# A change to a kernel

A Trainium2 kernel in raw Bass. Each change is traced through the code before it is run; then its result is given, and at the end why.

## The inputs

From the reference program:

~~~python
kernel_name = 'mk_flamingo_gated_d1_seqx_r4_d77ec5'
~~~

The reference program's inputs, by name, type and shape:

~~~text
x: float32 [4, 512, 512]
itok_BxS_13_99985: int32 [4, 512]
ctx_2048: float32 [4, 512, 512]
g_xattn: float32 [1]
g_ffn: float32 [1]
L0_ffn_w_gate: float32 [2048, 512]
L0_ffn_w_up: float32 [2048, 512]
L0_ffn_w_down: float32 [512, 2048]
~~~

## The kernel

This version passes the check below. Parts that the changes do not touch are left out, as marked.

~~~python
from contextlib import ExitStack
import concourse.bass as bass
from concourse import mybir
F32 = mybir.dt.float32
F32R = mybir.dt.float32r
BF16 = mybir.dt.bfloat16
I32 = mybir.dt.int32
I8 = mybir.dt.int8
ALU = mybir.AluOpType
ACT = mybir.ActivationFunctionType
AX_X = mybir.AxisListType.X
P = 128
T = 2048
D = 512
F = 2048
E = 4
NT = T // P
DC = D // P
# ... lines 19 to 22 left out
NI = NT + E - 1
# ... lines 24 to 26 left out
Q_EPS = 1e-5
QB = 128.0
MAGIC = 12582912.0
HAD_SCALE = float(F) ** -0.5
C_ID, C_H, C_TRI, C_ONE, C_IOTA = 0, P, 2 * P, 3 * P, 4 * P
C_TOK, C_ROW = 5 * P, 5 * P + NT
C_PART, C_N = 5 * P + 2 * NT, 5 * P + 2 * NT + 4
def ds(i, n=1):
    return bass.ds(i, n)
class Steps:
    def __init__(self, eng, sem, base=0):
        self.eng, self.sem, self.base, self.n = eng, sem, base, 0
    def did(self, ins):
        ins.then_inc(self.sem, 1)
        self.n += 1
        return self.n
    def wait(self, number=None):
        self.eng.wait_ge(self.sem, self.base + (self.n if number is None else number))
def gated_moe_bitnet_kernel(nc, x, ids, ctxt, wgate, wup, wdown, gates, consts, out):
    with ExitStack() as persistent:
        def sb(name, shape, dt, stack=persistent):
            return stack.enter_context(nc.sbuf_tensor(name, shape, dt))
        def sem(name):
            return persistent.enter_context(nc.semaphore(name))
        cst = sb("cst", [P, C_N], F32)
        ident = cst[:, C_ID:C_ID + P]
        had = cst[:, C_H:C_H + P]
        xs = sb("xs", [P, NT, D], F32)
        wq = sb("wq", [P, 3, DC * F], BF16)
        order = sb("order", [P, NT], I32)
        gate_in = sb("gate_in", [P, 2], F32)
        tanh_g = sb("tanh_g", [P, 2], F32)
        wabs = sb("wabs", [P, 4], F32)
        wsum = sb("wsum", [P, 3], F32)
        wmean = sb("wmean", [P, 3], F32)
        wscale = sb("wscale", [P, 3], F32)
        gate_c = sb("gate_c", [P, 1], F32)
        up_c = sb("up_c", [P, 1], F32)
        down_c = sb("down_c", [P, 1], F32)
        spacer = sb("spacer", [P, 1], F32)
        neg_half = sb("neg_half", [P, 1], F32)
        item_stats = sb("item_stats", [P, 2, 6], F32)
        item_mv = sb("item_mv", [P, 2, 2], F32)
        item_var = sb("item_var", [P, 2], F32)
        item_rstd = sb("item_rstd", [P, 2], F32)
        ffn_stats = sb("ffn_stats", [P, 2, 6], F32)
        ffn_mv = sb("ffn_mv", [P, 2, 2], F32)
        ffn_var = sb("ffn_var", [P, 2], F32)
# ... lines 75 to 80 stand in the diff
        xrec = sb("xrec", [P, 2], F32)
        xqs = sb("xqs", [P, 2], F32)
        gate_s = sb("gate_s", [P, 2], F32)
        up_s = sb("up_s", [P, NT], F32)
        early = ExitStack()
        stage = sb("stage", [P, 4, 4 * D], F32, early)
        ct_hi = sb("ct_hi", [P, E * DC, D], F32R, early)
        ct_lo = sb("ct_lo", [P, E * DC, D], F32R, early)
        scratch = sb("scratch", [P, 4, D], F32, early)
# ... lines 90 to 94 left out
        xT_hi = sb("xT_hi", [P, D], F32R, early)
        xT_lo = sb("xT_lo", [P, D], F32R, early)
        aT_hi = sb("aT_hi", [P, D], F32R, early)
        aT_lo = sb("aT_lo", [P, D], F32R, early)
        idt = sb("idt", [P, NT], I32, early)
        member = sb("member", [P, E, NT], F32, early)
        total = sb("total", [P, E * NT], F32, early)
        incl = sb("incl", [P, E * NT], F32, early)
        excl = sb("excl", [P, E * NT], F32, early)
# ... lines 104 to 127 left out
        late = ExitStack()
# ... lines 129 to 141 left out
        yamax = sb("yamax", [P, 2], F32, late)
        yrec = sb("yrec", [P, 2], F32, late)
        yqs = sb("yqs", [P, 2], F32, late)
        out_s = sb("out_s", [P, NT], F32, late)
        res = sb("res", [P, 2, D], F32, late)
        late.close()
        bank = [persistent.enter_context(nc.psum_tensor(f"bank{b}", [P, 512], F32)) for b in range(8)]
        ps_xT, ps_h, ps_aT, ps_y, ps_rank, ps_order, ps_wsum = (bank[b] for b in (0, 1, 2, 3, 4, 5, 6))
        ps_y_last = bank[4]
        ps_gate, ps_up, ps_mT, ps_had, ps_down = bank[0], (bank[1], bank[2]), (bank[3], bank[5]), bank[4], (bank[6], bank[7])
        end_had = (ps_had, ps_up[0])
        in_ids, in_small, in_gate = sem("in_ids"), sem("in_small"), sem("in_gate")
        in_slot = [sem(f"in_slot{c}") for c in range(4)]
        gathered = [sem(f"gathered{t}") for t in range(7)]
        dve_step, pool_step, act_step = sem("dve_step"), sem("pool_step"), sem("act_step")
        member_set, rank_done, picks_set, order_done, order_set = map(
            sem, ("member_set", "rank_done", "picks_set", "order_done", "order_set"))
        tables_set, tanh_done = sem("tables_set"), sem("tanh_done")
        ct_hi_set, ct_lo_set = sem("ct_hi_set"), sem("ct_lo_set")
        stats_set, rstd_set, xn_set = sem("stats_set"), sem("rstd_set"), sem("xn_set")
        xT_done, xT_hi_set, xT_lo_set = sem("xT_done"), sem("xT_hi_set"), sem("xT_lo_set")
        h_done, sil_set, act_set = sem("h_done"), sem("sil_set"), sem("act_set")
# ... lines 164 to 170 stand in the diff
        factor_c_set = sem("factor_c_set")
        pick_tile_set, row_picks_set = sem("pick_tile_set"), sem("row_picks_set")
        xrec_set, yamax_set, yrec_set = map(sem, ("xrec_set", "yamax_set", "yrec_set"))
        xqT_set = sem("xqT_set")
        gate_done, up_done, sg_set, prod_set = sem("gate_done"), sem("up_done"), sem("sg_set"), sem("prod_set")
        mixed_set, mT_done, mT_set = sem("mixed_set"), sem("mT_done"), sem("mT_set")
        had_done, y_set = sem("had_done"), sem("y_set")
        yqs_set, yround_set, yq_set, yq_end_set = map(
            sem, ("yqs_set", "yround_set", "yq_set", "yq_end_set"))
        down_done, res_set, sum_done = sem("down_done"), sem("res_set"), sem("sum_done")
        neg_had_set, yq_end_act = sem("neg_had_set"), sem("yq_end_act")
        yqT_set = [sem(f"yqT_set{m}") for m in range(NQ)]
        stored = [sem("stored0"), sem("stored1")]
        res_free = sem("res_free")
# ... lines 185 to 187 left out
        def _(sp):
            sp.dma_start(idt[:, :], ids).then_inc(in_ids, 16)
            sp.dma_start(cst[:, :], consts).then_inc(in_small, 16)
            sp.dma_start(gate_in[:, :], gates).then_inc(in_gate, 16)
            for e in range(E):
                sp.dma_start(stage[:, e, :], ctxt[:, e, :]).then_inc(in_slot[e], 16)
            for w in range(3):
                for c in range(4):
# ... lines 196 to 206 stand in the diff
            def turn_y(t, m):
                if t == NT - 2:
                    sp.wait_ge((yq_end_set, yq_end_act)[m // 2], m % 2 + 1)
                elif t == NT - 1:
                    sp.wait_ge((yq_end_set, yq_end_act)[m % 2], 2 + m // 2 + 1)
                else:
                    sp.wait_ge(yq_set, t * NQ + (m + 1))
                if t >= 1:
                    sp.wait_ge(down_done, (t - 1) * NQ + (m + 1))
                sp.dma_start_transpose(yqT[:, m, :, :], yq[:, t % 2, 512 * m:512 * (m + 1)]).then_inc(yqT_set[m], 16)
# ... lines 217 to 232 left out
        def _(pool):
# ... lines 234 to 238 left out
            def gather(t):
                pool.indirect_dma_start(out=xs[:, t, :], out_offset=None, in_=x,
                                        in_offset=bass.IndirectOffsetOnAxis(ap=order[:, t:t + 1], axis=0),
                                        bounds_check=T - 1).then_inc(gathered[min(t, 6)], 16)
            def item_scale(k, n):
                b = k % 2
                pool.wait_ge(stats_set, k + 1)
                nc.gpsimd.tensor_scalar(item_var[:, b:b + 1], item_mv[:, b, 1:2], 1.0, LN_EPS, ALU.mult,
                                        ALU.add).then_inc(pool_step, 1)
# ... lines 248 to 330 left out
        def _(pe):
            def f32_transposes(bank_, src, done):
                for c in range(4):
                    last = nc.tensor.transpose(bank_[:, c * P:(c + 1) * P], src(c), ident)
# ... lines 335 to 342 left out
            for half in range(2):
                pe.wait_ge(picks_set, 2 + half)
                for t in range(NT // 2 * half, NT // 2 * (half + 1)):
                    last = nc.tensor.matmul(ps_wsum[:, 0:2 * NT], pick_row[:, t, :],
# ... lines 347 to 356 left out
            def product(bank_, lhs_hi, lhs_lo, e, done):
                last = None
                for c in range(DC):
                    cols = slice(c * P, (c + 1) * P)
                    for n, (l, r) in enumerate(((lhs_hi, ct_hi), (lhs_hi, ct_lo), (lhs_lo, ct_hi))):
                        last = nc.tensor.matmul(bank_[:, :], l[:, cols], r[:, ds(e * DC + c), :],
                                                start=(c == 0 and n == 0), stop=(c == DC - 1 and n == 2))
                last.then_inc(done, 1)
            def x_transposes(k, b):
                pe.wait_ge(xn_set, k + 1)
                f32_transposes(ps_xT, lambda c: xn[:, b, c * P:(c + 1) * P], xT_done)
            def up_product(k, b, first=False):
                e = expert_of(k)
                pe.wait_ge(ct_hi_set, e + 1)
                pe.wait_ge(ct_lo_set, e + 1)
                pe.wait_ge(xT_hi_set, k + 1)
                pe.wait_ge(xT_lo_set, k + 1)
                if not first:
                    pe.wait_ge(act_set, k)
                product(ps_h, xT_hi[:, :], xT_lo[:, :], e, h_done)
            def a_transposes(k):
                pe.wait_ge(act_set, k + 1)
                f32_transposes(ps_aT, lambda c: act[:, c * P:(c + 1) * P], aT_done)
            def down_product(k, bank_=ps_y):
                e = expert_of(k)
                pe.wait_ge(aT_hi_set, k + 1)
                pe.wait_ge(aT_lo_set, k + 1)
                product(bank_, aT_hi[:, :], aT_lo[:, :], e, y_done)
            spin(24)
            pe.wait_ge(stats_set, 1)
            spin(5)
            x_transposes(0, 0)
            spin(6)
            pe.wait_ge(tables_set, 1)
            up_product(0, 0, first=True)
# ... lines 392 to 412 stand in the diff
                q = t * NQ + n
                if not (isinstance(q, int) and q == 0):
                    pe.wait_ge(sg_set, q)
                for c in range(DC):
                    last = nc.tensor.matmul(ps_gate[:, :], xqT[:, b, c, :],
                                            wq[:, 0, c * F + 512 * n:c * F + 512 * (n + 1)],
                                            start=(c == 0), stop=(c == DC - 1))
                last.then_inc(gate_done, 1)
                if not (isinstance(q, int) and q < 2):
                    pe.wait_ge(prod_set, q - 1)
                for c in range(DC):
                    last = nc.tensor.matmul(ps_up[n % 2][:, :], xqT[:, b, c, :],
                                            wq[:, 1, c * F + 512 * n:c * F + 512 * (n + 1)],
                                            start=(c == 0), stop=(c == DC - 1))
                last.then_inc(up_done, 1)
# ... lines 428 to 433 left out
            def hadamard(t, n, bank_):
                pe.wait_ge(mT_set, t * NQ + n + 1)
                for c in range(4):
                    last = nc.tensor.matmul(bank_[:, c * P:(c + 1) * P], mT[:, n % 2, c, :], had, start=True, stop=True)
                last.then_inc(had_done, 1)
            def down_product_int(t, b, m):
                pe.wait_ge(yqT_set[m], t * 16 + 16)
                for g in range(4):
                    block_ = (m + 2) % NQ * 4 + g
                    last = nc.tensor.matmul(ps_down[b][:, :], yqT[:, m, g, :], wq[:, 2, block_ * D:(block_ + 1) * D],
                                            start=(m == 0 and g == 0), stop=(m == 3 and g == 3))
                last.then_inc(down_done, 1)
            def body(t, b, gu=True, had_=True, down=True, down_last=True):
                for n in range(NQ):
                    y_quarter, t_down, b_down = (down, t - 3, 1 - b) if n == 3 else (down_last, t - 4, b)
                    m = (n - 3) % NQ
                    if had_:
# ... lines 451 to 457 stand in the diff
                        if not (isinstance(q, int) and q == 0):
                            pe.wait_ge(y_set, q)
                        hadamard(t - 2, n, ps_had)
                    if y_quarter:
                        if m == 0 and not (isinstance(t, int) and t < 5):
                            pe.wait_ge(res_set, t - 4)
                        down_product_int(t_down, b_down, m)
# ... lines 465 to 468 left out
            def last_hadamard(p):
# ... lines 470 to 474 left out
                for c in range(4):
                    nc.tensor.matmul(end_had[p % 2][:, c * P:(c + 1) * P], mT[:, upper, c, :], had, start=True, stop=False)
                    last = nc.tensor.matmul(end_had[p % 2][:, c * P:(c + 1) * P], mT[:, lower, c, :],
                                            had if p % 2 else neg_had[:, :], start=False, stop=True)
                last.then_inc(had_done, 1)
            def drain():
                Z, A, B, C = NT - 4, NT - 3, NT - 2, NT - 1
# ... lines 482 to 515 left out
                down_product_int(A, A % 2, 3)
                for t in (B, C):
                    pe.wait_ge(res_set, t - 1)
                    for m in range(NQ):
                        down_product_int(t, t % 2, m)
            pe.wait_ge(wq_set, 8)
            for t in range(4):
# ... lines 523 to 530 stand in the diff
                    body(t + b, b)
            for t in range(NT - 2, NT):
                body(t, t % 2)
            drain()
        @block.scalar
        def _(act_e):
            act_e.wait_ge(in_gate, 16)
            nc.scalar.activation(tanh_g[:, :], gate_in[:, :], ACT.Tanh).then_inc(tanh_done, 1)
            nc.scalar.activation(item_var[:, :], gate_in[:, :], ACT.Silu).then_inc(act_step, 1)
            for e in range(E):
                act_e.wait_ge(in_slot[e], 16)
                nc.scalar.activation(ct_hi[:, e * DC:(e + 1) * DC, :].rearrange("p c n -> p (c n)"), stage[:, e, :],
                                     ACT.Copy).then_inc(ct_hi_set, 1)
                if e == 0:
                    act_e.wait_ge(pick_tile_set, 1)
                    act_e.wait_ge(in_small, 16)
                    nc.scalar.activation(pick_part[:, :, 1, :], pick_tile[:, :, :], ACT.Copy,
                                         scale=cst[:, C_PART:C_PART + 1]).then_inc(row_picks_set, 1)
            def x_upper(k, b):
                act_e.wait_ge(xT_done, k + 1)
                nc.scalar.activation(xT_hi[:, :], ps_xT[:, :], ACT.Copy).then_inc(xT_hi_set, 1)
            def silu_h(k):
                act_e.wait_ge(h_done, k + 1)
                nc.scalar.activation(sil, ps_h[:, :], ACT.Silu).then_inc(sil_set, 1)
            def a_upper(k):
                act_e.wait_ge(aT_done, k + 1)
                nc.scalar.activation(aT_hi[:, :], ps_aT[:, :], ACT.Copy).then_inc(aT_hi_set, 1)
            def weight_abs(w, c):
                act_e.wait_ge(in_slot[c], w * 16 + 32)
# ... lines 560 to 605 stand in the diff
                    act_e.wait_ge(yq_set, q - 1)
                nc.scalar.activation(y8[:, m % 2, :], y[:, b, 512 * m:512 * (m + 1)], ACT.Copy,
                                     scale=yqs[:, b:b + 1]).then_inc(yround_set, 1)
            def y_widen(t, b, m):
                act_e.wait_ge(yround_set, t * NQ + m + 1)
                nc.scalar.activation(yq[:, b, 512 * m:512 * (m + 1)], y8[:, m % 2, :], ACT.Copy).then_inc(yq_set, 1)
            def mT_evacuate(t, n):
                q = t * NQ + n
                act_e.wait_ge(mT_done, q + 1)
                if not (isinstance(q, int) and q < 2):
                    act_e.wait_ge(had_done, q - 1)
                nc.scalar.activation(mT[:, n % 2, :, :].rearrange("p c m -> p (c m)"), ps_mT[n % 2][:, :],
                                     ACT.Copy).then_inc(mT_set, 1)
            def y_evacuate(t, b, n, bank_):
                act_e.wait_ge(had_done, t * NQ + n + 1)
                nc.scalar.activation(y[:, b, 512 * n:512 * (n + 1)], bank_[:, :], ACT.Copy).then_inc(y_set, 1)
            def body(t, b, gu=True, had_=True, rnd=True, rnd_last=True, xt=True):
                for n in range(NQ):
                    rounding, t_rnd, b_rnd = (rnd, t - 3, 1 - b) if n >= 1 else (rnd_last, t - 4, b)
                    m = (n - 1) % NQ
                    if had_:
                        mT_evacuate(t - 2, n)
                    if rounding and n != 1:
                        y_round(t_rnd, b_rnd, m)
                    if gu:
                        q = t * NQ + n
                        act_e.wait_ge(gate_done, q + 1)
                        if not (isinstance(q, int) and q < 2):
                            act_e.wait_ge(prod_set, q - 1)
                        if n == 0:
                            act_e.wait_ge(factors_set, t + 1)
                        nc.scalar.activation(sg[:, n % 2, :], ps_gate[:, :], ACT.Silu,
                                             scale=gate_s[:, b:b + 1]).then_inc(sg_set, 1)
                    if rounding and n == 1:
                        act_e.wait_ge(yqs_set, t_rnd + 1)
                        y_round(t_rnd, b_rnd, m)
                    if rounding:
                        y_widen(t_rnd, b_rnd, m)
                    if xt and n == 0:
                        ln_normalise(t + 1, 1 - b)
                    if xt and n == 2:
                        ln_round(t + 1, 1 - b)
                    if had_:
                        y_evacuate(t - 2, b, n, ps_had)
# ... lines 650 to 654 left out
            def end_integers(t, m, i):
# ... lines 656 to 660 left out
                else:
                    act_e.wait_ge(yq_end_act, i - 1)
                nc.scalar.activation(y8[:, i % 2, :], y[:, b, 512 * m:512 * (m + 1)], ACT.Copy,
                                     scale=yqs[:, b:b + 1]).then_inc(yround_set, 1)
                act_e.wait_ge(yround_set, (NT - 2) * NQ + i + 1)
                act_e.wait_ge(yqT_set[m], t * 16 - 16)
                nc.scalar.activation(yq[:, b, 512 * m:512 * (m + 1)], y8[:, i % 2, :],
                                     ACT.Copy).then_inc(yq_end_act, 1)
            def drain():
                Z, A, B, C = NT - 4, NT - 3, NT - 2, NT - 1
# ... lines 671 to 678 left out
                act_e.wait_ge(yqs_set, A + 1)
# ... lines 680 to 695 left out
                last_y(2)
                last_y(3)
                end_integers(C, 1, 2)
                end_integers(C, 3, 3)
            def last_y(p):
                n = LAST_ORDER[p]
                act_e.wait_ge(had_done, (NT - 1) * NQ + p + 1)
# ... lines 703 to 711 stand in the diff
                    body(t + b, b)
            for t in range(NT - 2, NT):
                body(t, t % 2, xt=t < NT - 1)
                if t == NT - 2:
                    nc.scalar.activation(neg_had[:, :], had, ACT.Copy, scale=-1.0).then_inc(neg_had_set, 1)
            drain()
        @block.vector
        def _(dve):
            tt, ts, stt = nc.vector.tensor_tensor, nc.vector.tensor_scalar, nc.vector.scalar_tensor_tensor
            st = Steps(dve, dve_step)
            dve.wait_ge(in_ids, 16)
            for e in range(1, E):
                st.did(ts(member[:, e, :], idt[:, :], float(PER_EXPERT * e), None, ALU.is_ge))
            st.did(nc.vector.memset(incl[:, :], 1.0))
            st.wait()
            st.did(ts(member[:, 0, :], member[:, 1, :], -1.0, 1.0, ALU.mult, ALU.add))
            for e in range(1, E - 1):
                last = tt(member[:, e, :], member[:, e, :], member[:, e + 1, :], ALU.subtract)
            last.then_inc(member_set, 1)
            def ct_lower(e):
                dve.wait_ge(ct_hi_set, e + 1)
                hi = ct_hi[:, e * DC:(e + 1) * DC, :].rearrange("p c n -> p (c n)")
                lo = ct_lo[:, e * DC:(e + 1) * DC, :].rearrange("p c n -> p (c n)")
                tt(lo, stage[:, e, :], hi.bitcast(F32), ALU.subtract).then_inc(ct_lo_set, 1)
# ... lines 736 to 739 left out
            st.wait()
            st.did(nc.vector.tensor_tensor_scan(excl[:, :], incl[:, :], total[:, :], 0.0, ALU.mult, ALU.add))
            st.wait()
            st.did(tt(excl[:, :], excl[:, :], total[:, :], ALU.subtract))
            st.wait()
            pl = place[:, :, :].rearrange("p e t -> p (e t)")
            st.did(tt(pl, ps_rank[:, 0:64], excl[:, :], ALU.add))
            st.wait()
            st.did(tt(pl, pl, member[:, :, :].rearrange("p e t -> p (e t)"), ALU.mult))
            st.wait()
            st.did(nc.vector.tensor_reduce(pos[:, :], place[:, :, :].rearrange("p e t -> p t e"), AX_X, ALU.add))
            st.wait()
# ... lines 752 to 761 left out
            def row_picks(half):
                own = slice(NT // 2 * half, NT // 2 * (half + 1))
# ... lines 764 to 808 left out
            L, X = N_LEAD, N_LEAD + E - 1
# ... lines 810 to 820 left out
            def tile_of(k):
                if isinstance(k, int) and k < N_LEAD:
                    return k
                return dve.value_load(tile_tab[0:1, ds(k)], min_val=0, max_val=NT - 1)
            def rows(tau):
                return xs[:, ds(tau), :].rearrange("p a n -> p (a n)")
            def stats(k, b, s, tau=None):
                tau = tile_of(k) if tau is None else tau
                s.did(nc.vector.bn_stats(item_stats[:, b, :], rows(tau)))
                s.wait()
                nc.vector.memset(spacer[:, :], 0.0)
                nc.vector.bn_aggr(item_mv[:, b, :], item_stats[:, b, :]).then_inc(stats_set, 1)
            def normalise(k, b, tau=None):
                tau = tile_of(k) if tau is None else tau
                dve.wait_ge(rstd_set, k + 1)
                dve.wait_ge(stats_set, k + 1)
                ts(xn[:, b, :], rows(tau), item_mv[:, b, 0:1], item_rstd[:, b:b + 1], ALU.subtract,
                   ALU.mult).then_inc(xn_set, 1)
            def x_lower(k, b):
                dve.wait_ge(xT_hi_set, k + 1)
                tt(xT_lo[:, :], ps_xT[:, :], xT_hi[:, :].bitcast(F32), ALU.subtract).then_inc(xT_lo_set, 1)
            def act_mul(k):
                dve.wait_ge(sil_set, k + 1)
                tt(act, ps_h[:, :], sil, ALU.mult).then_inc(act_set, 1)
            def a_lower(k):
                dve.wait_ge(aT_hi_set, k + 1)
                tt(aT_lo[:, :], ps_aT[:, :], aT_hi[:, :].bitcast(F32), ALU.subtract).then_inc(aT_lo_set, 1)
            def update(k, bank_=ps_y, tau=None):
                tau = tile_of(k) if tau is None else tau
                dve.wait_ge(y_done, k + 1)
                stt(rows(tau), bank_[:, :], weight[:, ds(k)], rows(tau), ALU.mult, ALU.add).then_inc(item_done, 1)
            ct_lower(0)
            dve.wait_ge(gathered[0], 16)
            stats(0, 0, st)
            dve.wait_ge(gathered[1], 16)
# ... lines 856 to 864 left out
            dve.wait_ge(gathered[2], 16)
            stats(2, 0, st)
            a_lower(0)
            normalise(2, 0)
            def ln_stats(t, b, s):
                s.did(nc.vector.bn_stats(ffn_stats[:, b, :], rows(t)))
            def ln_aggregate(t, b, s):
                s.wait()
                nc.vector.memset(spacer[:, :], 0.0)
                nc.vector.bn_aggr(ffn_mv[:, b, :], ffn_stats[:, b, :]).then_inc(fstats_set, 1)
            def ln_max(t, b, s):
                dve.wait_ge(xn2_set, t + 1)
                return s.did(nc.vector.tensor_reduce(xmax[:, b:b + 1], xn2[:, b, :], AX_X, ALU.max,
                                                     apply_absolute_value=True))
            def ln_clip(b, s, max_step):
                s.wait(max_step)
                ts(xamax[:, b:b + 1], xmax[:, b:b + 1], Q_EPS, None, ALU.max).then_inc(xamax_set, 1)
            def ln_reciprocal(t, b):
                dve.wait_ge(xamax_set, t + 1)
                nc.vector.reciprocal(xrec[:, b:b + 1], xamax[:, b:b + 1]).then_inc(xrec_set, 1)
            def ln_quantise(t, b):
                dve.wait_ge(xround_set, t + 1)
# ... lines 887 to 953 stand in the diff
                return s.did(nc.vector.tensor_reduce(ymax_part[:, b, part:part + 1], y[:, b, 512 * first:512 * end],
                                                     AX_X, ALU.max, apply_absolute_value=True))
            def y_max_all(b, s, part_step, parts=2):
                s.wait(part_step)
                return s.did(nc.vector.tensor_reduce(ymax[:, b:b + 1], ymax_part[:, b, 0:parts], AX_X, ALU.max))
            def y_clip(t, b, s, max_step):
                dve.wait_ge(factors_set, t + 1)
                s.wait(max_step)
                ts(yamax[:, b:b + 1], ymax[:, b:b + 1], up_s[:, ds(t)], Q_EPS, ALU.mult, ALU.max).then_inc(yamax_set, 1)
            def y_reciprocal(t, b):
                dve.wait_ge(yamax_set, t + 1)
                nc.vector.reciprocal(yrec[:, b:b + 1], yamax[:, b:b + 1]).then_inc(yrec_set, 1)
            def multiply(t, b, n):
                dve.wait_ge(sg_set, t * NQ + (n + 1))
                dve.wait_ge(up_done, t * NQ + (n + 1))
                tt(prod[:, b, 4 * n:4 * n + 4, :].rearrange("p c m -> p (c m)"), ps_up[n % 2][:, :],
                   sg[:, n % 2, :], ALU.mult).then_inc(prod_set, 1)
# ... lines 971 to 981 left out
            def finish(t, b):
                dve.wait_ge(down_done, t * NQ + NQ)
                dve.wait_ge(res_free, t + 1)
                stt(res[:, b, :], ps_down[b][:, :], out_s[:, ds(t)], rows(t), ALU.mult, ALU.add).then_inc(res_set, 1)
            def body(t, b, s, gu=True, bf=True, ym=True, rnd=True, fin=True, ln=True, ln2=True):
                o = 1 - b
                for n in range(NQ):
# ... lines 989 to 994 left out
                    if bf:
                        if n == 0:
                            dve.wait_ge(prod_set, (t - 1) * NQ + NQ)
                        else:
                            s.wait(bfly_step)
                        if n == 2 and not (isinstance(t, int) and t < 3):
# ... lines 1001 to 1003 left out
                    if rnd and n == 0 and not gu:
                        y_step = y_max(t - 3, o, 1, (2, 4), s)
                    if rnd and n == 1:
# ... lines 1007 to 1013 left out
                            bfly_step = s.did(butterfly(o, n, 1))
                    if rnd and n == 0:
                        y_step = y_max_all(o, s, y_step)
                    if ln and n == 1:
                        max_step = ln_max(t + 1, o, s)
                    if ln2 and n == 3:
                        ln_stats(t + 2, b, s)
# ... lines 1021 to 1032 stand in the diff
                        ln_aggregate(t + 2, b, s)
                    if rnd and n == 0:
                        y_clip(t - 3, o, s, y_step)
            def y_integers(t, b, m):
                quarter = y[:, b, 512 * m:512 * (m + 1)]
                st.did(ts(quarter, quarter, yqs[:, b:b + 1], MAGIC, ALU.mult, ALU.add))
                st.wait()
                dve.wait_ge(yqT_set[m], t * 16 - 16)
                ts(yq[:, b, 512 * m:512 * (m + 1)], quarter, MAGIC, QB - 1, ALU.subtract,
                   ALU.min).then_inc(yq_end_set, 1)
            def end_scales(t, step, parts):
                b = t % 2
                step = y_max_all(b, st, step, parts)
                y_clip(t, b, st, step)
                y_reciprocal(t, b)
                dve.wait_ge(yrec_set, t + 1)
                ts(yqs[:, b:b + 1], yrec[:, b:b + 1], up_s[:, t:t + 1], QB, ALU.mult, ALU.mult).then_inc(yqs_set, 1)
                st.did(ts(out_s[:, t:t + 1], yamax[:, b:b + 1], down_c[:, :], None, ALU.mult))
            def drain():
                Z, A, B, C = NT - 4, NT - 3, NT - 2, NT - 1
# ... lines 1053 to 1055 left out
                step = y_max(A, A % 2, 1, (2, 4), st)
                level = st.did(butterfly(c, 0, 1))
                end_scales(A, step, 2)
                for n in (1, 2):
                    st.wait(level)
# ... lines 1061 to 1063 left out
                    last = butterfly(c, n, 1)
                    if n == 1:
                        level = st.did(last)
                    else:
                        last.then_inc(mixed_set, 1)
                y_max(B, B % 2, 0, (0, 2), st)
                step = y_max(B, B % 2, 1, (2, 4), st)
                end_scales(B, step, 2)
# ... lines 1072 to 1075 left out
                for p in range(NQ):
# ... lines 1077 to 1080 left out
                    step = st.did(nc.vector.tensor_reduce(ymax_part[:, c, p:p + 1], y[:, c, 512 * n:512 * (n + 1)],
                                                          AX_X, ALU.max, apply_absolute_value=True))
                end_scales(C, step, NQ)
                dve.wait_ge(yqs_set, C + 1)
                for m in (0, 2):
                    y_integers(C, c, m)
                finish(B, B % 2)
# ... lines 1088 to 1098 stand in the diff
            base, per = st.n, st.n - before
            with dve.Fori(2, NT // 2 - 1) as pair:
                for b in range(2):
                    t = pair * 2
                    s = Steps(dve, dve_step, (t + (b - 4)) * per + base)
                    body(t + b, b, s)
                    assert s.n == per, s.n
            st.n += (NT - 6) * per
            for t in range(NT - 2, NT):
                body(t, t % 2, st, **flags(t))
            drain()
def constants():
# ... lines 1111 to 1118 left out
    c[:, C_ONE:C_ONE + P] = 1.0
# ... lines 1120 to 1151 left out
~~~

## The check

Each version is built for the chip and then run in the instruction-level simulator with its race detector on. The run must end, and the outputs must be finite and agree with the reference within bounds. A version can fail by a data race, a semaphore race, a deadlock, NaN or inf, wrong values, a read of memory that it has not written, or a refusal by the build. The simulator fills memory that was never written with NaN and refuses most reads of bytes that still belong to an earlier tile.

## Change 1, to the kernel above

~~~diff
--- before.py
+++ after.py
@@ -75,6 +75,7 @@
         ffn_rstd = sb("ffn_rstd", [P, 2], F32)
         ffn_shift = sb("ffn_shift", [P, 2], F32)
         xn2 = sb("xn2", [P, 2, D], F32)
+        w8 = xn2[:, :, :].bitcast(I8)
         xq = sb("xq", [P, 2, D], BF16)
         xmax = sb("xmax", [P, 2], F32)
         xamax = sb("xamax", [P, 2], F32)
@@ -164,7 +165,7 @@
         aT_done, aT_hi_set, aT_lo_set = sem("aT_done"), sem("aT_hi_set"), sem("aT_lo_set")
         y_done, item_done = sem("y_done"), sem("item_done")
         wabs_set, wsum_done = sem("wabs_set"), sem("wsum_done")
-        wclip_set, wq_set = sem("wclip_set"), sem("wq_set")
+        wscale_set, wround_set, wq_set = sem("wscale_set"), sem("wround_set"), sem("wq_set")
         fstats_set, frstd_set, xq_set = sem("fstats_set"), sem("frstd_set"), sem("xq_set")
         xamax_set, factors_set, xn2_set, xqs_set, xround_set = map(
             sem, ("xamax_set", "factors_set", "xn2_set", "xqs_set", "xround_set"))
@@ -196,11 +197,13 @@
                     if w == 0:
                         sp.wait_ge(ct_lo_set, c + 1)
                     else:
-                        sp.wait_ge(wq_set, 4 * (w - 1) + c + 1)
+                        sp.wait_ge(wround_set, 4 * (w - 1) + c + 1)
                     sp.dma_start(stage[:, c, :], W_DRAM[w][:, c, :]).then_inc(in_slot[c], 16)
-            sp.wait_ge(wq_set, 9)
+            sp.wait_ge(wround_set, 9)
             def turn_x(t):
                 sp.wait_ge(xq_set, t + 1)
+                if t == 1:
+                    sp.wait_ge(gate_done, 1)
                 if t >= 2:
                     sp.wait_ge(up_done, NQ * (t - 1))
                 sp.dma_start_transpose(xqT[:, t % 2, :, :], xq[:, t % 2, :]).then_inc(xqT_set, 16)
@@ -392,21 +395,16 @@
             x_transposes(1, 1)
             spin(14)
             a_transposes(0)
-            def round_(w, last=False):
-                for i in range(6):
-                    k = w * 6 + (i + 1)
-                    up_product(k, (i + 1) % 2)
-                    if not (last and i == 5):
-                        x_transposes(k + 1, i % 2)
-                    down_product(k - 1)
-                    a_transposes(k)
-                    if i == 2:
-                        pe.wait_ge(wabs_set, w * 4 + 4)
-                        nc.tensor.matmul(ps_wsum[:, 0:4], cst[:, C_ONE:C_ONE + P],
-                                         wabs[:, :], start=True, stop=True).then_inc(wsum_done, 1)
-            with pe.Fori(0, 2) as w:
-                round_(w)
-            round_(2, last=True)
+            for k in range(1, NI):
+                up_product(k, k % 2)
+                if k + 1 < NI:
+                    x_transposes(k + 1, 1 - k % 2)
+                down_product(k - 1)
+                a_transposes(k)
+                if k % 5 == 3 and k // 5 < 3:
+                    pe.wait_ge(wabs_set, k // 5 * 4 + 4)
+                    nc.tensor.matmul(ps_wsum[:, 0:4], cst[:, C_ONE:C_ONE + P],
+                                     wabs[:, :], start=True, stop=True).then_inc(wsum_done, 1)
             def gate_up(t, b, n):
                 if n == 0:
                     pe.wait_ge(xqT_set, t * 16 + 16)
@@ -451,7 +449,7 @@
                         mix_transposes(t - 2, b, n)
                     if gu:
                         if isinstance(t, int) and t == 0 and n == 1:
-                            pe.wait_ge(aT_lo_set, NI)
+                            down_product(NI - 1, ps_y_last)
                         gate_up(t, b, n)
                     if had_:
                         q = (t - 2) * NQ + n
@@ -523,8 +521,6 @@
                 if t == 3:
                     pe.wait_ge(wq_set, 12)
                 body(t, t % 2, had_=t >= 2, down=t >= 3, down_last=False)
-                if t == 0:
-                    down_product(NI - 1, ps_y_last)
             with pe.Fori(2, NT // 2 - 1) as pair:
                 for b in range(2):
                     t = pair * 2
@@ -560,46 +556,50 @@
                 nc.scalar.activation(wq[:, 2, c * F:(c + 1) * F], stage[:, c, :], ACT.Abs,
                                      accum_out=wabs[:, c:c + 1]).then_inc(wabs_set, 1)
             def weight_round(w, c):
-                act_e.wait_ge(wclip_set, w * 4 + (c + 1))
-                act_e.wait_ge(ct_hi_set, E)
-                nc.scalar.activation(wq[:, ds(w), c * F:(c + 1) * F].rearrange("p a n -> p (a n)"),
-                                     stage[:, c, :], ACT.Copy, bias=-MAGIC).then_inc(wq_set, 1)
+                j = 4 * w + c
+                act_e.wait_ge(wscale_set, w + 1)
+                if j >= 2:
+                    act_e.wait_ge(wq_set, j - 1)
+                nc.scalar.activation(w8[:, j % 2, :], stage[:, c, :], ACT.Copy,
+                                     scale=wscale[:, w:w + 1]).then_inc(wround_set, 1)
             x_upper(0, 0)
             silu_h(0)
             x_upper(1, 1)
             a_upper(0)
             def ln_normalise(t, b):
                 act_e.wait_ge(frstd_set, t + 1)
-                act_e.wait_ge(ct_hi_set, E)
+                if isinstance(t, int) and t < 2:
+                    act_e.wait_ge(wq_set, 11 + t)
                 nc.scalar.activation(xn2[:, b, :], xs[:, ds(t), :].rearrange("p a n -> p (a n)"), ACT.Identity,
                                      scale=ffn_rstd[:, b:b + 1], bias=ffn_shift[:, b:b + 1]).then_inc(xn2_set, 1)
             def ln_round(t, b):
                 act_e.wait_ge(xqs_set, t + 1)
                 nc.scalar.activation(xn2[:, b, :], xn2[:, b, :], ACT.Copy, bias=MAGIC,
                                      scale=xqs[:, b:b + 1]).then_inc(xround_set, 1)
-            def round_(w, last=False):
-                for i in range(6):
-                    k = w * 6 + (i + 1)
-                    if last and i == 5:
-                        ln_round(0, 0)
-                    silu_h(k)
-                    if not (last and i == 5):
-                        x_upper(k + 1, i % 2)
-                    if i == 0 and w >= 1:
-                        weight_round(w - 1, 3)
-                    if 1 <= i <= 2:
-                        weight_abs(w, 2 * i - 1)
-                    if 3 <= i <= 4:
-                        weight_round(w, i - 3)
-                    a_upper(k)
-                    if i < 2:
-                        weight_abs(w, 2 * i)
-                    if last and i == 4:
-                        ln_normalise(0, 0)
-                    if i == 5:
-                        weight_round(w, 2)
-            for w in range(3):
-                round_(w, last=w == 2)
+            for k in range(1, NI):
+                w, i = k // 5, k % 5
+                silu_h(k)
+                if k + 1 < NI:
+                    x_upper(k + 1, 1 - k % 2)
+                if w < 3 and i in (2, 3):
+                    weight_abs(w, 2 * i - 3)
+                if w < 3 and i == 4:
+                    weight_round(w, 0)
+                if w >= 1 and i == 0:
+                    weight_round(w - 1, 2)
+                if k == NI - 2:
+                    ln_round(0, 0)
+                a_upper(k)
+                if w < 3 and i in (1, 2):
+                    weight_abs(w, 2 * i - 2)
+                if w < 3 and i == 4:
+                    weight_round(w, 1)
+                if w >= 1 and i == 0:
+                    weight_round(w - 1, 3)
+                if k >= NI - 3 and k < NI - 1:
+                    ln_normalise(k - (NI - 3), k - (NI - 3))
+                if k == NI - 1:
+                    ln_round(1, 1)
             def y_round(t, b, m):
                 q = t * NQ + m
                 if not (isinstance(q, int) and q < 2):
@@ -703,9 +703,7 @@
                 nc.scalar.activation(y[:, (NT - 1) % 2, 512 * n:512 * (n + 1)], end_had[p % 2][:, :],
                                      ACT.Copy).then_inc(y_set, 1)
             for t in range(4):
-                body(t, t % 2, had_=t >= 2, rnd=t >= 3, rnd_last=False)
-                if t == 0:
-                    weight_round(2, 3)
+                body(t, t % 2, had_=t >= 2, rnd=t >= 3, rnd_last=False, xt=t >= 1)
             with act_e.Fori(2, NT // 2 - 1) as pair:
                 for b in range(2):
                     t = pair * 2
@@ -887,67 +885,76 @@
                 if not (isinstance(t, int) and t < 2):
                     dve.wait_ge(xqT_set, t * 16 - 16)
                 ts(xq[:, b, :], xn2[:, b, :], MAGIC, QB - 1, ALU.subtract, ALU.min).then_inc(xq_set, 1)
-            def round_(w, s, last=False):
-                for i in range(6):
-                    k = w * 6 + (i + 1)
-                    b = (i + 1) % 2
-                    c = i - 2
-                    more = not (last and i >= 4)
-                    if more:
-                        tau_next = tile_of(k + 2)
-                    tau_update = tile_of(k - 1)
-                    act_mul(k)
-                    if last and i == 5:
-                        ln_quantise(0, 0)
-                        a_lower(k)
-                    else:
-                        x_lower(k + 1, 1 - b)
-                    if w == 0 and i < 3:
-                        dve.wait_ge(gathered[i + 3], 16)
-                    if w == 0 and i == 3:
-                        dve.wait_ge(gathered[6], 16 * (NT - 6))
-                    if i > 0:
-                        dve.wait_ge(item_done, k - 1)
-                    if last and i == 4:
-                        ln_stats(0, 0, s)
-                        ln_aggregate(0, 0, s)
-                    if more:
-                        stats(k + 2, b, s, tau_next)
-                    update(k - 1, tau=tau_update)
-                    if more:
-                        dve.wait_ge(item_done, k)
-                        normalise(k + 2, b, tau_next)
-                    if not (last and i == 5):
-                        a_lower(k)
-                    if last and i == 3:
-                        s.did(ts(gate_c[:, :], wmean[:, 0:1], 1.0 / QB, None, ALU.mult))
-                        s.did(ts(up_c[:, :], wmean[:, 1:2], HAD_SCALE / QB, None, ALU.mult))
-                        ts(down_c[:, :], wmean[:, 2:3], tanh_g[:, 1:2], 1.0 / QB, ALU.mult,
-                           ALU.mult).then_inc(factor_c_set, 1)
-                    if last and i == 4:
-                        step = ln_max(0, 0, s)
-                        ln_clip(0, s, step)
-                        ln_reciprocal(0, 0)
-                        dve.wait_ge(xrec_set, 1)
-                        ts(xqs[:, 0:1], xrec[:, 0:1], QB, 1.0, ALU.mult, ALU.mult).then_inc(xqs_set, 1)
-                        ln_stats(1, 1, s)
-                        ln_aggregate(1, 1, s)
-                    if i == 2:
-                        dve.wait_ge(wsum_done, w + 1)
-                        s.did(nc.vector.tensor_reduce(wsum[:, ds(w)], ps_wsum[:, 0:4], AX_X, ALU.add))
-                        s.wait()
-                        s.did(ts(wmean[:, ds(w)], wsum[:, ds(w)], 1.0 / (D * F), Q_EPS, ALU.mult, ALU.max))
-                        s.wait()
-                        s.did(nc.vector.reciprocal(wscale[:, ds(w)], wmean[:, ds(w)]))
-                        s.wait()
-                    if i >= 2:
-                        s.did(ts(stage[:, c, :], stage[:, c, :], wscale[:, ds(w)], 1.0, ALU.mult, ALU.min))
-                        s.wait()
-                        ts(stage[:, c, :], stage[:, c, :], -1.0, MAGIC, ALU.max, ALU.add).then_inc(wclip_set, 1)
-                dve.wait_ge(item_done, w * 6 + 6)
-            for w in range(3):
-                round_(w, st, last=w == 2)
-            dve.wait_ge(wq_set, 11)
+            def weight_scale(w):
+                own = slice(w, w + 1)
+                dve.wait_ge(wsum_done, w + 1)
+                st.did(nc.vector.tensor_reduce(wsum[:, own], ps_wsum[:, 0:4], AX_X, ALU.add))
+                st.wait()
+                st.did(ts(wmean[:, own], wsum[:, own], 1.0 / (D * F), Q_EPS, ALU.mult, ALU.max))
+                st.wait()
+                nc.vector.reciprocal(wscale[:, own], wmean[:, own]).then_inc(wscale_set, 1)
+            def weight_clip(w, c):
+                j = 4 * w + c
+                dve.wait_ge(wround_set, j + 1)
+                ts(wq[:, w, c * F:(c + 1) * F], w8[:, j % 2, :], 1.0, -1.0, ALU.min, ALU.max).then_inc(wq_set, 1)
+            def ln_scale_first(t, b):
+                step = ln_max(t, b, st)
+                ln_clip(b, st, step)
+                ln_reciprocal(t, b)
+            for k in range(1, NI):
+                b, w, i = k % 2, k // 5, k % 5
+                more = k + 2 < NI
+                if more:
+                    tau_next = tile_of(k + 2)
+                tau_update = tile_of(k - 1)
+                act_mul(k)
+                if k + 1 < NI:
+                    x_lower(k + 1, 1 - b)
+                if k <= 3:
+                    dve.wait_ge(gathered[k + 2], 16)
+                if k == 4:
+                    dve.wait_ge(gathered[6], 16 * (NT - 6))
+                if k == NI - 2:
+                    ln_scale_first(0, 0)
+                    dve.wait_ge(xrec_set, 1)
+                    ts(xqs[:, 0:1], xrec[:, 0:1], QB, 1.0, ALU.mult, ALU.mult).then_inc(xqs_set, 1)
+                if k > 1:
+                    dve.wait_ge(item_done, k - 1)
+                if more:
+                    stats(k + 2, b, st, tau_next)
+                if k == NI - 1:
+                    ln_scale_first(1, 1)
+                    a_lower(k)
+                update(k - 1, tau=tau_update)
+                if more:
+                    dve.wait_ge(item_done, k)
+                    normalise(k + 2, b, tau_next)
+                if k >= NI - 3 and k < NI - 1:
+                    dve.wait_ge(item_done, k)
+                    ln_stats(k - (NI - 3), k - (NI - 3), st)
+                    ln_aggregate(k - (NI - 3), k - (NI - 3), st)
+                if k < NI - 1:
+                    a_lower(k)
+                if k >= NI - 2:
+                    ln_quantise(k - (NI - 2), k - (NI - 2))
+                if i == 3 and w < 3:
+                    weight_scale(w)
+                if i == 4 and w < 3:
+                    weight_clip(w, 0)
+                if i == 4 and w == 2:
+                    st.did(ts(gate_c[:, :], wmean[:, 0:1], 1.0 / QB, None, ALU.mult))
+                    st.did(ts(up_c[:, :], wmean[:, 1:2], HAD_SCALE / QB, None, ALU.mult))
+                    ts(down_c[:, :], wmean[:, 2:3], tanh_g[:, 1:2], 1.0 / QB, ALU.mult,
+                       ALU.mult).then_inc(factor_c_set, 1)
+                if i == 0 and w >= 1:
+                    weight_clip(w - 1, 1)
+                    weight_clip(w - 1, 2)
+                if i == 1 and 1 <= w < 3:
+                    weight_clip(w - 1, 3)
+                if k == NI - 2:
+                    weight_clip(2, 3)
+            dve.wait_ge(item_done, NI - 1)
+            dve.wait_ge(wround_set, 12)
             def y_max(t, b, part, quarters, s):
                 first, end = quarters
                 dve.wait_ge(y_set, t * NQ + end)
@@ -1021,12 +1028,9 @@
                     if ym and n == 2:
                         y_max(t - 2, b, 0, (0, 2), s)
                     if gu:
-                        late = isinstance(t, int) and t == 1
-                        if late and n == 1:
+                        multiply(t, b, n)
+                        if isinstance(t, int) and t == 0 and n == 1:
                             update(NI - 1, ps_y_last)
-                            multiply(t, b, 0)
-                        if not (late and n == 0):
-                            multiply(t, b, n)
                     if ln and n == 1:
                         ln_clip(o, s, max_step)
                     if ln2 and n == 3:
@@ -1088,11 +1092,9 @@
                 finish(C, c)
             def flags(t):
                 return dict(gu=t < NT, bf=1 <= t <= NT, ym=2 <= t < NT, rnd=3 <= t, fin=4 <= t,
-                            ln=t < NT - 1, ln2=t < NT - 2)
+                            ln=1 <= t < NT - 1, ln2=t < NT - 2)
             for t in range(4):
                 before = st.n
-                if t == 1:
-                    dve.wait_ge(wq_set, 12)
                 body(t, t % 2, st, **flags(t))
                 if t == 1:
                     dve.wait_ge(item_done, NI)
~~~

### Trace

1. Hunks in order.
   - `w8` is an int8 view of `xn2`.
   - `wclip_set` gives way to `wscale_set` and `wround_set`.
   - SP reloads `stage` on `wround_set`; `turn_x(1)` also waits for `gate_done` 1.
   - PE's item loop is unrolled over k = 1..18 (NI = 19), and the wsum matmul sits at k = 3, 8, 13.
   - `down_product(18, ps_y_last)` (bank 4) moves into body(0), n = 1.
   - ACT rounds weights to `w8`. `ln_normalise` and `ln_round` of tiles 0 and 1 come before the body.
   - DVE clips `w8` into `wq`, does both first quantisations early, and runs `update(18)` in body(0).
   - Flags `xt` and `ln` now start at t = 1.

2. Shape and legality. `xn2` is [128, 2, 512] fp32, so each half is 2048 bytes and `w8[:, j % 2, :]` holds 2048 int8, equal to one `stage[:, c, :]`. ACT Copy with a pointer scale into `y8`, and a widening read of `y8`, are already used in the same way. DVE reads int8 and writes bf16 in SBUF. Are the values the same? Old: clip, then round through MAGIC. New: round to an integer, then `1.0, -1.0, ALU.min, ALU.max`. Rounding and clipping to ±1 commute, and weight over mean magnitude stays far inside int8.

3. `w8` slots. Round j waits `wq_set` ≥ j-1, so clips 0..j-2 are complete and slot j % 2 has been read. Clip j waits `wround_set` j+1.
   - ACT: k=4 gives j=0,1; k=5 gives j=2 (needs wq 1) and j=3 (needs wq 2).
   - DVE: k=4 clips 0; k=5 clips 1,2; k=6 clips 3.
   - Could ACT at j=3 block DVE? `a_upper(5)` precedes j=3 and `a_lower(5)` needs only that; clip 1 then needs `wround_set` 2. No cycle.
   - Middle: j=4 at k=9 needs wq 3, set at k=5.
   - Last: j=10 at k=15 needs wq 9. Clip 8 comes at k=14, so it is met. j=11 needs wq 10, clip 9 at k=15. Clip 11 is at k=17. All twelve occur once, in order.

4. Stage reload. `weight_abs(w, c)` waits `w * 16 + 32`: abs(1,0) at k=6 after round 0 (k=4), abs(1,3) at k=8 after round 3 (k=5), abs(2,3) at k=13 after round 7 (k=10). A reload waits for the round, the last reader of the slot. abs also writes `wq[:, 2, ...]`, which clip(2,c) overwrites; the chain wabs_set → PE → wsum_done → wscale_set → round → clip orders it.

5. PE at k=3 waits wabs 4. ACT's abs(0,3) stands before `a_upper(3)`, needing only its load. DVE's `weight_scale(0)` follows `a_lower(3)`, and PE's matmul follows `a_transposes(3)`. No cycle. The reuse of `wabs` by abs(1,0) at k=6 follows `silu_h(6)`, whose product PE issues after the matmul; bank 6 is rewritten at k=8, after DVE has passed several `a_lower` steps.

6. `xn2` shared with `w8`. `ln_normalise(0,0)` at ACT k=16 waits `wq_set` 11 (clip 10, slot 0 free, DVE k=15). `ln_normalise(1,1)` at k=17 waits 12 (clip 11, slot 1). Both halves are closed by `act_e.wait_ge(wq_set, 11 + t)`.

7. Tail, possible deadlock.
   - DVE k=16: `ln_stats(0)` after item_done 16. Old code also had updates 0..15 done there.
   - ACT k=16 normalises tile 0 after `a_upper(16)`.
   - DVE k=17: ln_max(0) needs xn2_set 1, then sets xqs_set 1. ACT k=17 rounds before `a_upper(17)`. DVE updates item 16, does `ln_stats(1)` after item_done 17, then `a_lower(17)`, quantise 0, clip 11. ACT's normalise 1 needs fstats 2 and wq 12, both met without later ACT work.
   - DVE k=18: `ln_scale_first(1,1)` gives xrec 2; `a_lower(18)` needs `a_upper(18)`, before ACT's `ln_round(1,1)`. That round needs xqs_set 2, which comes from a GpSimd line left out. It is unchanged and used to produce the same value from the same xrec 2. Nothing printed makes it need body(0).

8. `a_lower(18)` now precedes `update(17)`. Could PE overwrite bank 3 before the update reads? The product released is `down_product(NI - 1, ps_y_last)`, which writes bank 4. For k ≤ 17 the update still comes first. `aT_lo` is overwritten only after aT_done 19, which PE issues behind `down_product(17)`.

9. Body(0) banks. `gate_up(0,0)` writes bank 0 (PE has seen xT_lo 19) and bank 1 (act_set 19 seen). At n=1 the up product writes bank 2, that is `ps_aT`; the removed `pe.wait_ge(aT_lo_set, NI)` is replaced by the aT_hi and aT_lo waits inside `down_product(18)`, issued before `gate_up`. Bank 4 is next written by `hadamard(0, ...)` in body(2), behind mixed_set from DVE's body(1), after update 18 in DVE order. DVE's `multiply(0,1)` then `update(18)` match PE's order: no wait on later DVE work.

10. Shared late and early memory. Late declarations are partly left out. The stage reads end at `dve.wait_ge(wround_set, 12)`, which replaces wq 11 and 12. The old deferral of `multiply(1, 0)` until update 18 is gone; now y_done 19 is met in body(0), before any body(1) multiply. `turn_x(0)` may run from k=17 rather than k=18, guarded by `wround_set` 9, the same stage slot as before. Whether `xqT` lies wholly there is in left-out lines; the threshold 9 fits slot 0.

11. Semaphore race on `xqT_set`? xq_set 2 can now come before PE has waited for 16, so two transposes could share the count. The Trainium skill on DMA bandwidth and descriptors says two in-flight DMAs on one semaphore can satisfy a wait early. `sp.wait_ge(gate_done, 1)` closes it: the gate product follows PE's wait for 16. `turn_x(2)` needs xq_set 3, from DVE's body(1); the exact quantise line is left out, but that body has `multiply(1,0)` already at n = 0, needing up_done 5 and hence PE's wait for 32.

12. `xqs_set` has two producers: DVE's first, then the second after xrec 2, which follows ACT's use of the first. `fstats_set` stays 0, 1, 2... The Steps count `per` is taken at t=3, where flags are unchanged.

13. Forecast: no fault is found. The riskiest access is the fp32 normalise into bytes last used as `w8`, closed by the 11 + t wait; the transpose count is closed by gate_done 1. Residual risk lies in the left-out late layout and GpSimd order.

Verdict before the run: it passes the check (chance of passing: 82 in 100).

### Result

The version passed the check.

## Why change 1 passed

A near version failed with a semaphore race:

~~~text
SemaphoreRace: SP (I-87) increments semaphore 159:xqT_set from 16 to 32 and is not ordered after PE (I-3514)'s wait for it >= 16, which can be met by SP (I-85) (incremented it to 16) and also by this update: on hardware the wait may pass after either.
~~~

From that version to this one:

~~~diff
--- before.py
+++ after.py
@@ -203,4 +203,6 @@
             def turn_x(t):
                 sp.wait_ge(xq_set, t + 1)
+                if t == 1:
+                    sp.wait_ge(gate_done, 1)
                 if t >= 2:
                     sp.wait_ge(up_done, NQ * (t - 1))
~~~

The change moves `ln_quantise` of tile 1 out of DVE's body(0) into the item loop at k = 18. So `xq_set` can reach 2 before PE executes `pe.wait_ge(xqT_set, t * 16 + 16)` for t = 0. Both transposes raise the same `xqT_set`. `turn_x(1)` has no `up_done` wait, because that starts at t >= 2.

The added line is `sp.wait_ge(gate_done, 1)`. The first gate product follows PE's wait for 16, so its increment proves that the wait has passed before the second transpose is issued.

The near version differs only by lacking these two lines. Its message says that SP I-87 raises `xqT_set` from 16 to 32 and is not ordered after PE I-3514's wait for 16, which I-85 or this update can meet.

The deciding rule fits the message: an increment must be ordered after a wait that it could also meet, or after the increments that the wait counted. The Trainium skill on DMA bandwidth and descriptors gives the ground: two DMAs in flight on one semaphore can fill a count before the first has landed.

In the kernel before the change, the tile 1 scaling ran in body(0). There `multiply(0,0)` needed `up_done` 1, after PE's wait. The quantise call is not printed, but `ln_quantise` for tile 1 waits for `xround_set` 2, which ACT's `ln_round(1, 1)` raised in body(0) at n = 2, after its waits on `gate_done`.

The trace in hindsight. The forecast was right. Step 11 decided it: it named the early `xq_set` 2, the shared `xqT_set` and the `gate_done` 1 wait that orders the second transpose after PE's wait. Steps 8 and 9 each hold a false statement, though neither changes the forecast. Step 8 says that `a_lower(18)` now precedes `update(17)`, but the removed loop already had that order, in its branch `if last and i == 5`. Step 9 says that `multiply(0,1)` then `update(18)` match PE's order, but PE issues `down_product(NI - 1, ps_y_last)` before `gate_up` at n = 1; there is no deadlock because `gate_up(0, 0, 1)` does not wait for the update. Recounted: rounds 10 and 11 need `wq_set` 9 and 10, clips 8 and 9 fall at k = 14 and k = 15, and clip 11 falls at k = 17; the normalise waits are 11 and 12. Steps 7 and 12 rest on an unprinted GpSimd line for the second `xqs_set`, step 9 on an unprinted wait before the hadamard bank, step 10 on the late layout, and step 11 partly on the unprinted quantise call for tile 2. The pass settles these doubts for the checker only; the chip was not run.

To carry over. When work is moved earlier so that a second DMA on one counting semaphore can be issued sooner, check that something still orders its issue after the consumer's wait for the first DMA's count, or after the first DMA's completion.
